# A change to a kernel

A Trainium2 kernel in Tile for eight cores. Each change is traced through the code before it is run; then its result is given, and at the end why.

## The inputs

From the reference program:

~~~python
kernel_name = 'mk_adj_preln_d1_adj_r2_890202'
_drawn_inputs = setup_float32
def setup_float32(seed: int=0):
    np.random.seed(seed)
    _w = jnp.asarray
    def _rec_inputs():
        import jax
        import jax.numpy as jnp
        _gk = jax.random.key(0)
        x = -0.0005207 + 1.001 * jax.random.normal(jax.random.fold_in(_gk, 1), (8192, 128), jnp.float32)
        _a = jax.random.bernoulli(jax.random.fold_in(_gk, 2), 0.000976562, (8192, 8192))
        _a = jnp.logical_or(_a, jnp.swapaxes(_a, -1, -2))
        _a = jnp.logical_or(_a, jnp.eye(8192, dtype=bool))
        _af = _a.astype(jnp.float32)
        _af = _af * jax.random.uniform(jax.random.fold_in(_gk, 3), (8192, 8192), jnp.float32, 0.05, 1)
        adj = _af
        return (x, adj)
    x, adj = _rec_inputs()
    def _L0_gnn_setup():
        import jax, jax.numpy as jnp
        import numpy as np
        N = 8192
        IN_DIM = 128
        OUT_DIM = 128
        def _message(X, A, W):
            deg = jnp.sum(A, axis=1, keepdims=True)
            A_norm = A / jnp.where(deg > 0, deg, 1.0)
            return A_norm @ X @ W
        key = jax.random.key(0)
        k1, k2, k3, k4 = jax.random.split(key, 4)
        X = jax.random.normal(k1, (N, IN_DIM), dtype=jnp.float32)
        A = jax.random.uniform(k2, (N, N), dtype=jnp.float32)
        W_in = jax.random.normal(k3, (IN_DIM, OUT_DIM), dtype=jnp.float32) / np.sqrt(IN_DIM)
        W_out = jax.random.normal(k4, (IN_DIM, OUT_DIM), dtype=jnp.float32) / np.sqrt(IN_DIM)
        return {'X': X, 'A': A, 'W_in': W_in, 'W_out': W_out}
    _L0_gnn_all = _L0_gnn_setup()
    _L0_gnn_in = {k: v for k, v in _L0_gnn_all.items() if k in ('W_in', 'W_out')}
    del _L0_gnn_all
    return {'x': x, 'adj': adj, 'L0_gnn_W_in': _L0_gnn_in['W_in'], 'L0_gnn_W_out': _L0_gnn_in['W_out']}
def setup_float32(seed=0):
    import zlib
    import numpy as np
    out = dict(_drawn_inputs(seed))
    spreads = {}
    factors = {}
    for name, (base, spread) in spreads.items():
        noise = np.random.default_rng([zlib.crc32(name.encode()), seed]).standard_normal(out[name].shape)
        drawn = base * np.exp(spread * noise) if base else spread * noise
        out[name] = jnp.asarray(drawn.astype(out[name].dtype))
    for name, factor in factors.items():
        out[name] = (out[name] * factor).astype(out[name].dtype)
    return out
def setup_inputs():
    return {k: jnp.asarray(v).astype(jnp.bfloat16) for k, v in setup_float32(0).items()}
~~~

## The kernel

This version passes the check below.

~~~python
import concourse.bass as bass
import concourse.tile as tile
from concourse import mybir
from concourse.masks import make_identity
from contextlib import ExitStack
FP32 = mybir.dt.float32
BF16 = mybir.dt.bfloat16
U32 = mybir.dt.uint32
ALU = mybir.AluOpType
ACTF = mybir.ActivationFunctionType
GROUPS = [list(range(8))]
EPS = 1e-5
W = 130
ZW = 260
RING = 6
def input_shard_spec():
    return {}
def kernel(tc, ins, outs):
    nc = tc.nc
    x, adj = ins["x"], ins["adj"]
    w_in, w_out = ins["L0_gnn_W_in"], ins["L0_gnn_W_out"]
    out = outs[0]
    with ExitStack() as es:
        const = es.enter_context(tc.tile_pool(name="const", bufs=1))
        lpool = es.enter_context(tc.tile_pool(name="lpool", bufs=RING))
        tpool = es.enter_context(tc.tile_pool(name="tpool", bufs=2))
        zpool = es.enter_context(tc.tile_pool(name="zpool", bufs=2))
        ps = es.enter_context(
            tc.tile_pool(name="ps", bufs=1, space=bass.MemoryType.PSUM)
        )
        pid = nc.sync.partition_id()
        xs = const.tile([128, 4, 256], BF16, name="xs")
        xv = x[:, :].rearrange("(g k c q s) d -> c g q k (s d)", g=4, k=4, c=8, s=2)
        for g in range(4):
            nc.sync.dma_start(
                out=xs[32 * g : 32 * g + 32, :, :],
                in_=xv[bass.ds(pid, 1), g, :, :, :].rearrange("o q k e -> (o q) k e"),
            )
        wi = const.tile([128, 128], BF16, name="wi")
        wo = const.tile([128, 128], BF16, name="wo")
        nc.scalar.dma_start(out=wi[:], in_=w_in[:, :])
        nc.scalar.dma_start(out=wo[:], in_=w_out[:, :])
        av = adj[:, :].rearrange(
            "(a t c r s) (g k j) -> c t k g r s a j", a=4, t=4, c=8, s=2, g=4, k=4
        )
        lt = {}
        def load(kp, t2):
            t = lpool.tile([128, 2, 4, 512], BF16, name="lt")
            lt[kp, t2] = t
            for g in range(4):
                nc.sync.dma_start(
                    out=t[32 * g : 32 * g + 32, :, :, :],
                    in_=av[bass.ds(pid, 1), t2, kp, g, :, :, :, :].rearrange(
                        "o r s a j -> (o r) s a j"
                    ),
                )
        gran = [(kp, t2) for kp in range(4) for t2 in range(4)]
        for n in range(2):
            load(*gran[n])
        ident = const.tile([128, 128], BF16, name="ident")
        make_identity(nc, ident[:])
        sel = const.tile([128, 4, 4, 32], BF16, name="sel")
        for g in range(4):
            nc.gpsimd.tensor_copy(
                sel[:, :, g, :], ident[:].rearrange("p (a r) -> p a r", a=4)
            )
        gall = const.tile([128, 4, 8, 2 * W], BF16, name="gall")
        zrecv = [const.tile([128, 8, ZW], BF16, name=f"zrecv{k}") for k in range(4)]
        oall = const.tile([128, 4, 8, 256], BF16, name="oall")
        cc = es.enter_context(
            tc.collective(
                replica_groups=GROUPS,
                shared_outs=[gall[:], *[z[:] for z in zrecv], oall[:]],
                sems=12,
            )
        )
        st = const.tile([128, 8, 6], FP32, name="st")
        mv = const.tile([128, 8, 2], FP32, name="mv")
        rstd = const.tile([128, 8], FP32, name="rstd")
        epst = const.tile([128, 1], FP32, name="epst")
        nc.gpsimd.memset(epst[:], EPS)
        hn = const.tile([128, 8, 128], BF16, name="hn")
        hT = const.tile([128, 8, 128], BF16, name="hT")
        h4 = const.tile([128, 4, 8, 128], BF16, name="h4")
        gmine = const.tile([128, 4, 2, W], BF16, name="gmine")
        nc.gpsimd.memset(gmine[:, :, :, 128:130], 1.0)
        def norm(kp):
            ts = (2 * kp, 2 * kp + 1)
            for t in ts:
                nc.vector.bn_stats(st[:, t, :], xs[:, kp, 128 * (t % 2) : 128 * (t % 2) + 128])
            for t in ts:
                nc.vector.bn_aggr(mv[:, t, :], st[:, t, :])
            rs = rstd[:, 2 * kp : 2 * kp + 2]
            nc.scalar.activation(
                rs, mv[:, 2 * kp : 2 * kp + 2, 1], ACTF.Sqrt, bias=epst[:]
            )
            nc.vector.reciprocal(rs, rs)
            for t in ts:
                nc.vector.tensor_scalar(
                    hn[:, t, :],
                    xs[:, kp, 128 * (t % 2) : 128 * (t % 2) + 128],
                    mv[:, t, 0:1],
                    rstd[:, t : t + 1],
                    op0=ALU.subtract,
                    op1=ALU.mult,
                )
        def project(kp):
            pt = ps.tile([128, 2, 128], BF16, name="y0")
            for s in range(2):
                nc.tensor.transpose(pt[:, s, :], hn[:, 2 * kp + s, :], ident[:])
            nc.vector.tensor_scalar(
                hT[:, 2 * kp : 2 * kp + 2, :], pt[:], 0.0, None, op0=ALU.max
            )
            pg = ps.tile([128, 2, 128], FP32, name="y1")
            for s in range(2):
                nc.tensor.matmul(
                    pg[:, s, :], lhsT=hT[:, 2 * kp + s, :], rhs=wi[:], start=True, stop=True
                )
            nc.vector.tensor_copy(gmine[:, kp, :, 0:128], pg[:])
            inc = cc.remote_dma_broadcast_einops(
                gall[:, kp, :, :],
                gmine[:, kp, :, :].rearrange("p s w -> p (s w)"),
                remote_sem=cc.sems[kp],
                repeat="R p f -> S p R f",
            )
            cc.wait_inc(cc.sems[kp], inc, acquire=[gall[:, kp, :, :]])
        def spread(kp):
            for a2 in range(2):
                ph = ps.tile([128, 2, 256], FP32, name=("y2", "m")[a2])
                for aa in range(2):
                    nc.tensor.matmul(
                        ph[:, aa, :],
                        lhsT=sel[:, 2 * a2 + aa, :, :].rearrange("p g r -> p (g r)"),
                        rhs=hn[:, 2 * kp : 2 * kp + 2, :].rearrange("p t d -> p (t d)"),
                        start=True,
                        stop=True,
                    )
                dst = h4[:, 2 * a2 : 2 * a2 + 2, 2 * kp : 2 * kp + 2, :].rearrange(
                    "p a t d -> p a (t d)"
                )
                nc.scalar.activation(dst, ph[:], ACTF.Relu)
        norm(0)
        project(0)
        spread(0)
        for n in range(2, 16):
            load(*gran[n])
        for kp in range(1, 4):
            norm(kp)
            project(kp)
            spread(kp)
        zb = {}
        tt = {}
        zs = {}
        yb = [None] * 3
        junk_a = const.tile([128, 1024], BF16, name="junk_a")
        junk_v = const.tile([128, 512], BF16, name="junk_v")
        xo = const.tile([128, 8, 128], FP32, name="xo")
        omine = const.tile([128, 4, 256], BF16, name="omine")
        def do_z(kp, t2):
            if t2 == 0:
                zb[kp] = [ps.tile([128, 512], FP32, name=f"z{g}") for g in range(4)]
                zs[kp] = zpool.tile([128, 8, ZW], BF16, name="zs")
            for s in range(2):
                for a in range(4):
                    for g in range(4):
                        nc.tensor.matmul(
                            zb[kp][g][:],
                            lhsT=h4[32 * g : 32 * g + 32, a, 2 * t2 + s, :],
                            rhs=lt[kp, t2][32 * g : 32 * g + 32, s, a, :],
                            start=(t2 == 0 and s == 0 and a == 0),
                            stop=(t2 == 3 and s == 1 and a == 3),
                            tile_position=(32 * g, 0),
                        )
            if t2 == 3:
                for g in range(4):
                    dst = zs[kp][:, :, 64 * g : 64 * g + 64]
                    src = zb[kp][g][:].rearrange("p (c j) -> p c j", c=8)
                    if g % 2:
                        nc.scalar.copy(dst, src)
                    else:
                        nc.vector.tensor_copy(dst, src)
        def do_t(kp, t2):
            if t2 == 0:
                tt[kp] = tpool.tile([128, 8, 1024, 2], BF16, name="tt")
            src = (
                lt[kp, t2][:]
                .rearrange("p s a j -> p (s a j)")
                .bitcast(U32)
                .rearrange("p (a b c) -> p b a c", a=8, b=8)
            )
            dst = (
                tt[kp][:]
                .rearrange("p b i s -> p (b i s)")
                .bitcast(U32)
                .rearrange("p (b t a r) -> p t b a r", b=8, t=4, a=8)
            )
            for b in range(0, 8, 4):
                nc.vector.transpose(dst[:, t2, b : b + 4, :, :], src[:, b : b + 4, :, :])
        def do_c(kp):
            cs = zs[kp][:].rearrange("p c w -> p (c w)").bitcast(FP32)
            for b in range(8):
                for s in range(2):
                    acc = cs[:, 130 * b + 128 + s : 130 * b + 129 + s]
                    if (2 * b + s) % 4 == 3:
                        nc.vector.scalar_tensor_tensor(
                            junk_v[:],
                            tt[kp][:, b, 0:512, s],
                            1.0,
                            tt[kp][:, b, 512:1024, s],
                            op0=ALU.mult,
                            op1=ALU.add,
                            accum_out=acc,
                        )
                    else:
                        nc.scalar.activation(
                            junk_a[:], tt[kp][:, b, :, s], ACTF.Copy, accum_out=acc
                        )
        def send_z(kp):
            inc = cc.remote_dma_broadcast_einops(
                zrecv[kp][:],
                zs[kp][:],
                remote_sem=cc.sems[4 + kp],
                rearrange="R p S f -> S p R f",
            )
            cc.wait_inc(cc.sems[4 + kp], inc, acquire=[zrecv[kp][:]])
        def do_y(kp, t2):
            if yb[0] is None:
                for i in range(3):
                    yb[i] = ps.tile([128, 3, 129], FP32, name=f"y{i}")
            for i in (2 * t2, 2 * t2 + 1):
                for b in range(8):
                    for s in range(2):
                        nc.tensor.matmul(
                            yb[i // 3][:, i % 3, :],
                            lhsT=tt[kp][:, b, 128 * i : 128 * i + 128, s],
                            rhs=gall[:, kp, b, s * W : s * W + 129],
                            start=(kp == 0 and b == 0 and s == 0 and i % 3 == 0),
                            stop=(kp == 3 and b == 7 and s == 1),
                            skip_group_check=True,
                        )
        def guarded_reciprocal(dst, src, name):
            ok = const.tile([128, 2], FP32, name=name)
            nc.vector.tensor_scalar(ok[:], src, 0.0, None, op0=ALU.is_gt)
            nc.vector.tensor_mul(dst, src, ok[:])
            nc.vector.tensor_scalar(
                ok[:], ok[:], -1.0, 1.0, op0=ALU.mult, op1=ALU.add
            )
            nc.vector.tensor_add(dst, dst, ok[:])
            nc.vector.reciprocal(dst, dst)
        def do_xo(kp):
            cdeg = const.tile([128, 2], FP32, name=f"cdeg{kp}")
            rc = const.tile([128, 2], FP32, name=f"rc{kp}")
            cr = zrecv[kp][:].rearrange("p c w -> p (c w)").bitcast(FP32)
            cr = cr.rearrange("p (c w) -> p w c", c=8)
            nc.vector.tensor_reduce(
                cdeg[:], cr[:, 128:130, :], axis=mybir.AxisListType.X, op=ALU.add
            )
            guarded_reciprocal(rc[:], cdeg[:], f"okc{kp}")
            pz = ps.tile([128, 2, 128], FP32, name="m")
            for s in range(2):
                for c in range(8):
                    nc.tensor.matmul(
                        pz[:, s, :],
                        lhsT=zrecv[kp][:, c, 0:256].rearrange("p (m s) -> p s m", s=2)[
                            :, s, :
                        ],
                        rhs=wo[:],
                        start=(c == 0),
                        stop=(c == 7),
                    )
            for s in range(2):
                nc.vector.scalar_tensor_tensor(
                    xo[:, 2 * kp + s, :],
                    pz[:, s, :],
                    rc[:, s : s + 1],
                    xs[:, kp, 128 * s : 128 * s + 128],
                    op0=ALU.mult,
                    op1=ALU.add,
                )
        ov = out[:, :].rearrange("(g k c q s) d -> k g q c (s d)", g=4, k=4, c=8, s=2)
        def finish(kp):
            rdeg = const.tile([128, 2], FP32, name=f"rdeg{kp}")
            rr = const.tile([128, 2], FP32, name=f"rr{kp}")
            for s in range(2):
                i = 2 * kp + s
                nc.vector.tensor_copy(rdeg[:, s : s + 1], yb[i // 3][:, i % 3, 128:129])
            guarded_reciprocal(rr[:], rdeg[:], f"okr{kp}")
            for s in range(2):
                i = 2 * kp + s
                nc.vector.scalar_tensor_tensor(
                    omine[:, kp, 128 * s : 128 * s + 128],
                    yb[i // 3][:, i % 3, 0:128],
                    rr[:, s : s + 1],
                    xo[:, i, :],
                    op0=ALU.mult,
                    op1=ALU.add,
                )
            inc = cc.remote_dma_broadcast_einops(
                oall[:, kp, :, :],
                omine[:, kp, :],
                remote_sem=cc.sems[8 + kp],
                repeat="R p f -> S p R f",
            )
            cc.wait_inc(cc.sems[8 + kp], inc, acquire=[oall[:, kp, :, :]])
            for g in range(4):
                (nc.sync if g % 2 else nc.scalar).dma_start(
                    out=ov[kp, g, :, :, :], in_=oall[32 * g : 32 * g + 32, kp, :, :]
                )
        def pairs(kp, t2s):
            for t2 in t2s:
                do_z(kp, t2)
                do_t(kp, t2)
        pairs(0, (0, 1))
        do_y(0, 0)
        do_y(0, 1)
        pairs(0, (2, 3))
        do_c(0)
        send_z(0)
        do_y(0, 2)
        do_y(0, 3)
        pairs(1, (0, 1))
        do_y(1, 0)
        do_y(1, 1)
        pairs(1, (2, 3))
        do_c(1)
        send_z(1)
        do_xo(0)
        do_y(1, 2)
        do_y(1, 3)
        pairs(2, (0, 1, 2, 3))
        do_c(2)
        send_z(2)
        do_xo(1)
        do_y(2, 0)
        pairs(3, (0, 1, 2))
        do_y(2, 1)
        do_xo(2)
        pairs(3, (3,))
        do_c(3)
        send_z(3)
        do_y(3, 0)
        finish(0)
        do_y(3, 1)
        finish(1)
        do_y(2, 2)
        do_y(3, 2)
        finish(2)
        do_y(2, 3)
        do_xo(3)
        do_y(3, 3)
        finish(3)
~~~

## The check

Each version is built for the chip and then run in the instruction-level simulator with its race detector on. The run must end, and the outputs must be finite and agree with the reference within bounds. A version can fail by a data race, a semaphore race, a deadlock, NaN or inf, wrong values, a read of memory that it has not written, or a refusal by the build. The simulator fills memory that was never written with NaN and refuses most reads of bytes that still belong to an earlier tile. Tile gives a tile its slot at its first write; tiles of one tag take their slots in the order in which the code first writes them, while other ready work may be reordered; a deadlock over slots is found when the kernel is built.

## Change 1, to the kernel above

~~~diff
--- before.py
+++ after.py
@@ -67,11 +67,13 @@
         gall = const.tile([128, 4, 8, 2 * W], BF16, name="gall")
         zrecv = [const.tile([128, 8, ZW], BF16, name=f"zrecv{k}") for k in range(4)]
         oall = const.tile([128, 4, 8, 256], BF16, name="oall")
+        c3 = const.tile([128, 8, 2, 2], FP32, name="c3")
+        c3recv = const.tile([128, 8, 2, 2], FP32, name="c3recv")
         cc = es.enter_context(
             tc.collective(
                 replica_groups=GROUPS,
-                shared_outs=[gall[:], *[z[:] for z in zrecv], oall[:]],
-                sems=12,
+                shared_outs=[gall[:], *[z[:] for z in zrecv], oall[:], c3recv[:]],
+                sems=13,
             )
         )
         st = const.tile([128, 8, 6], FP32, name="st")
@@ -84,39 +86,58 @@
         h4 = const.tile([128, 4, 8, 128], BF16, name="h4")
         gmine = const.tile([128, 4, 2, W], BF16, name="gmine")
         nc.gpsimd.memset(gmine[:, :, :, 128:130], 1.0)
-        def norm(kp):
-            ts = (2 * kp, 2 * kp + 1)
-            for t in ts:
-                nc.vector.bn_stats(st[:, t, :], xs[:, kp, 128 * (t % 2) : 128 * (t % 2) + 128])
-            for t in ts:
+        def stats(kp):
+            for t in (2 * kp, 2 * kp + 1):
+                d0 = 128 * (t % 2)
+                nc.vector.bn_stats(st[:, t, :], xs[:, kp, d0 : d0 + 128])
+            for t in (2 * kp, 2 * kp + 1):
                 nc.vector.bn_aggr(mv[:, t, :], st[:, t, :])
-            rs = rstd[:, 2 * kp : 2 * kp + 2]
+        def root(t0, t1):
             nc.scalar.activation(
-                rs, mv[:, 2 * kp : 2 * kp + 2, 1], ACTF.Sqrt, bias=epst[:]
-            )
-            nc.vector.reciprocal(rs, rs)
-            for t in ts:
+                rstd[:, t0:t1], mv[:, t0:t1, 1], ACTF.Sqrt, bias=epst[:]
+            )
+        def recip(t0, t1):
+            nc.vector.reciprocal(rstd[:, t0:t1], rstd[:, t0:t1])
+        def scale(kp):
+            for t in (2 * kp, 2 * kp + 1):
+                d0 = 128 * (t % 2)
                 nc.vector.tensor_scalar(
                     hn[:, t, :],
-                    xs[:, kp, 128 * (t % 2) : 128 * (t % 2) + 128],
+                    xs[:, kp, d0 : d0 + 128],
                     mv[:, t, 0:1],
                     rstd[:, t : t + 1],
                     op0=ALU.subtract,
                     op1=ALU.mult,
                 )
+        def spread(kp, a2):
+            ph = ps.tile([128, 2, 256], FP32, name=("y2", "m")[a2])
+            for aa in range(2):
+                nc.tensor.matmul(
+                    ph[:, aa, :],
+                    lhsT=sel[:, 2 * a2 + aa, :, :].rearrange("p g r -> p (g r)"),
+                    rhs=hn[:, 2 * kp : 2 * kp + 2, :].rearrange("p t d -> p (t d)"),
+                    start=True,
+                    stop=True,
+                )
+            dst = h4[:, 2 * a2 : 2 * a2 + 2, 2 * kp : 2 * kp + 2, :].rearrange(
+                "p a t d -> p a (t d)"
+            )
+            return dst, ph
         def project(kp):
             pt = ps.tile([128, 2, 128], BF16, name="y0")
             for s in range(2):
                 nc.tensor.transpose(pt[:, s, :], hn[:, 2 * kp + s, :], ident[:])
-            nc.vector.tensor_scalar(
-                hT[:, 2 * kp : 2 * kp + 2, :], pt[:], 0.0, None, op0=ALU.max
-            )
+            d0, p0 = spread(kp, 0)
+            d1, p1 = spread(kp, 1)
+            nc.scalar.activation(hT[:, 2 * kp : 2 * kp + 2, :], pt[:], ACTF.Relu)
+            nc.vector.tensor_scalar(d1, p1[:], 0.0, None, op0=ALU.max)
             pg = ps.tile([128, 2, 128], FP32, name="y1")
             for s in range(2):
                 nc.tensor.matmul(
                     pg[:, s, :], lhsT=hT[:, 2 * kp + s, :], rhs=wi[:], start=True, stop=True
                 )
-            nc.vector.tensor_copy(gmine[:, kp, :, 0:128], pg[:])
+            nc.scalar.copy(gmine[:, kp, :, 0:128], pg[:])
+            nc.scalar.activation(d0, p0[:], ACTF.Relu)
             inc = cc.remote_dma_broadcast_einops(
                 gall[:, kp, :, :],
                 gmine[:, kp, :, :].rearrange("p s w -> p (s w)"),
@@ -124,30 +145,8 @@
                 repeat="R p f -> S p R f",
             )
             cc.wait_inc(cc.sems[kp], inc, acquire=[gall[:, kp, :, :]])
-        def spread(kp):
-            for a2 in range(2):
-                ph = ps.tile([128, 2, 256], FP32, name=("y2", "m")[a2])
-                for aa in range(2):
-                    nc.tensor.matmul(
-                        ph[:, aa, :],
-                        lhsT=sel[:, 2 * a2 + aa, :, :].rearrange("p g r -> p (g r)"),
-                        rhs=hn[:, 2 * kp : 2 * kp + 2, :].rearrange("p t d -> p (t d)"),
-                        start=True,
-                        stop=True,
-                    )
-                dst = h4[:, 2 * a2 : 2 * a2 + 2, 2 * kp : 2 * kp + 2, :].rearrange(
-                    "p a t d -> p a (t d)"
-                )
-                nc.scalar.activation(dst, ph[:], ACTF.Relu)
-        norm(0)
-        project(0)
-        spread(0)
         for n in range(2, 16):
             load(*gran[n])
-        for kp in range(1, 4):
-            norm(kp)
-            project(kp)
-            spread(kp)
         zb = {}
         tt = {}
         zs = {}
@@ -156,6 +155,10 @@
         junk_v = const.tile([128, 512], BF16, name="junk_v")
         xo = const.tile([128, 8, 128], FP32, name="xo")
         omine = const.tile([128, 4, 256], BF16, name="omine")
+        slot_of = {0: (0, 0), 2: (0, 1), 3: (0, 2), 1: (1, 0), 4: (1, 1), 5: (1, 2), 6: (2, 0), 7: (2, 1)}
+        def y_of(i):
+            bank, slot = slot_of[i]
+            return yb[bank][:, slot, :]
         def do_z(kp, t2):
             if t2 == 0:
                 zb[kp] = [ps.tile([128, 512], FP32, name=f"z{g}") for g in range(4)]
@@ -171,14 +174,14 @@
                             stop=(t2 == 3 and s == 1 and a == 3),
                             tile_position=(32 * g, 0),
                         )
-            if t2 == 3:
-                for g in range(4):
-                    dst = zs[kp][:, :, 64 * g : 64 * g + 64]
-                    src = zb[kp][g][:].rearrange("p (c j) -> p c j", c=8)
-                    if g % 2:
-                        nc.scalar.copy(dst, src)
-                    else:
-                        nc.vector.tensor_copy(dst, src)
+        def evac_z(kp):
+            for g in range(4):
+                dst = zs[kp][:, :, 64 * g : 64 * g + 64]
+                src = zb[kp][g][:].rearrange("p (c j) -> p c j", c=8)
+                if g % 2:
+                    nc.scalar.copy(dst, src)
+                else:
+                    nc.vector.tensor_copy(dst, src)
         def do_t(kp, t2):
             if t2 == 0:
                 tt[kp] = tpool.tile([128, 8, 1024, 2], BF16, name="tt")
@@ -196,25 +199,44 @@
             )
             for b in range(0, 8, 4):
                 nc.vector.transpose(dst[:, t2, b : b + 4, :, :], src[:, b : b + 4, :, :])
-        def do_c(kp):
-            cs = zs[kp][:].rearrange("p c w -> p (c w)").bitcast(FP32)
+        def column_sums(kp, acc_of, i0, i1, on_dve):
+            half = (i1 - i0) // 2
             for b in range(8):
                 for s in range(2):
-                    acc = cs[:, 130 * b + 128 + s : 130 * b + 129 + s]
-                    if (2 * b + s) % 4 == 3:
+                    if 2 * b + s in on_dve:
                         nc.vector.scalar_tensor_tensor(
-                            junk_v[:],
-                            tt[kp][:, b, 0:512, s],
+                            junk_v[:, 0:half],
+                            tt[kp][:, b, i0 : i0 + half, s],
                             1.0,
-                            tt[kp][:, b, 512:1024, s],
+                            tt[kp][:, b, i0 + half : i1, s],
                             op0=ALU.mult,
                             op1=ALU.add,
-                            accum_out=acc,
+                            accum_out=acc_of(b, s),
                         )
                     else:
                         nc.scalar.activation(
-                            junk_a[:], tt[kp][:, b, :, s], ACTF.Copy, accum_out=acc
+                            junk_a[:, 0 : i1 - i0],
+                            tt[kp][:, b, i0:i1, s],
+                            ACTF.Copy,
+                            accum_out=acc_of(b, s),
                         )
+        def do_c(kp):
+            cs = zs[kp][:].rearrange("p c w -> p (c w)").bitcast(FP32)
+            column_sums(
+                kp,
+                lambda b, s: cs[:, 130 * b + 128 + s : 130 * b + 129 + s],
+                0,
+                1024,
+                (3, 7, 11, 15),
+            )
+        def do_c3(h):
+            column_sums(
+                3,
+                lambda b, s: c3[:, b, s, h : h + 1],
+                512 * h,
+                512 * h + 512,
+                (2, 5, 8, 11, 13, 15),
+            )
         def send_z(kp):
             inc = cc.remote_dma_broadcast_einops(
                 zrecv[kp][:],
@@ -223,6 +245,14 @@
                 rearrange="R p S f -> S p R f",
             )
             cc.wait_inc(cc.sems[4 + kp], inc, acquire=[zrecv[kp][:]])
+        def send_c3():
+            inc = cc.remote_dma_broadcast_einops(
+                c3recv[:].rearrange("p c s h -> p c (s h)"),
+                c3[:].rearrange("p c s h -> p c (s h)"),
+                remote_sem=cc.sems[12],
+                rearrange="R p S f -> S p R f",
+            )
+            cc.wait_inc(cc.sems[12], inc, acquire=[c3recv[:]])
         def do_y(kp, t2):
             if yb[0] is None:
                 for i in range(3):
@@ -231,31 +261,34 @@
                 for b in range(8):
                     for s in range(2):
                         nc.tensor.matmul(
-                            yb[i // 3][:, i % 3, :],
+                            y_of(i),
                             lhsT=tt[kp][:, b, 128 * i : 128 * i + 128, s],
                             rhs=gall[:, kp, b, s * W : s * W + 129],
-                            start=(kp == 0 and b == 0 and s == 0 and i % 3 == 0),
+                            start=(kp == 0 and b == 0 and s == 0 and slot_of[i][1] == 0),
                             stop=(kp == 3 and b == 7 and s == 1),
                             skip_group_check=True,
                         )
-        def guarded_reciprocal(dst, src, name):
-            ok = const.tile([128, 2], FP32, name=name)
-            nc.vector.tensor_scalar(ok[:], src, 0.0, None, op0=ALU.is_gt)
-            nc.vector.tensor_mul(dst, src, ok[:])
-            nc.vector.tensor_scalar(
-                ok[:], ok[:], -1.0, 1.0, op0=ALU.mult, op1=ALU.add
-            )
-            nc.vector.tensor_add(dst, dst, ok[:])
+        def guarded_reciprocal(dst, src, low):
+            nc.vector.tensor_scalar(low, src, 0.0, None, op0=ALU.is_le)
+            nc.vector.scalar_tensor_tensor(
+                dst, src, 0.0, low, op0=ALU.max, op1=ALU.add
+            )
             nc.vector.reciprocal(dst, dst)
+        rc = const.tile([128, 8], FP32, name="rc")
+        rr = const.tile([128, 8], FP32, name="rr")
+        low = const.tile([128, 8], FP32, name="low")
+        cdeg = const.tile([128, 8], FP32, name="cdeg")
+        def do_rc(kp):
+            two = slice(2 * kp, 2 * kp + 2)
+            if kp == 3:
+                cr, axis = c3recv[:].rearrange("p c s h -> p s c h"), mybir.AxisListType.XY
+            else:
+                cr = zrecv[kp][:].rearrange("p c w -> p (c w)").bitcast(FP32)
+                cr = cr.rearrange("p (c w) -> p w c", c=8)[:, 128:130, :]
+                axis = mybir.AxisListType.X
+            nc.vector.tensor_reduce(cdeg[:, two], cr, axis=axis, op=ALU.add)
+            guarded_reciprocal(rc[:, two], cdeg[:, two], low[:, two])
         def do_xo(kp):
-            cdeg = const.tile([128, 2], FP32, name=f"cdeg{kp}")
-            rc = const.tile([128, 2], FP32, name=f"rc{kp}")
-            cr = zrecv[kp][:].rearrange("p c w -> p (c w)").bitcast(FP32)
-            cr = cr.rearrange("p (c w) -> p w c", c=8)
-            nc.vector.tensor_reduce(
-                cdeg[:], cr[:, 128:130, :], axis=mybir.AxisListType.X, op=ALU.add
-            )
-            guarded_reciprocal(rc[:], cdeg[:], f"okc{kp}")
             pz = ps.tile([128, 2, 128], FP32, name="m")
             for s in range(2):
                 for c in range(8):
@@ -272,25 +305,30 @@
                 nc.vector.scalar_tensor_tensor(
                     xo[:, 2 * kp + s, :],
                     pz[:, s, :],
-                    rc[:, s : s + 1],
+                    rc[:, 2 * kp + s : 2 * kp + s + 1],
                     xs[:, kp, 128 * s : 128 * s + 128],
                     op0=ALU.mult,
                     op1=ALU.add,
                 )
         ov = out[:, :].rearrange("(g k c q s) d -> k g q c (s d)", g=4, k=4, c=8, s=2)
         def finish(kp):
-            rdeg = const.tile([128, 2], FP32, name=f"rdeg{kp}")
-            rr = const.tile([128, 2], FP32, name=f"rr{kp}")
-            for s in range(2):
-                i = 2 * kp + s
-                nc.vector.tensor_copy(rdeg[:, s : s + 1], yb[i // 3][:, i % 3, 128:129])
-            guarded_reciprocal(rr[:], rdeg[:], f"okr{kp}")
+            two = slice(2 * kp, 2 * kp + 2)
+            if kp == 0:
+                for i in range(2):
+                    guarded_reciprocal(
+                        rr[:, i : i + 1], y_of(i)[:, 128:129], low[:, i : i + 1]
+                    )
+            else:
+                bank, slot = slot_of[2 * kp]
+                guarded_reciprocal(
+                    rr[:, two], yb[bank][:, slot : slot + 2, 128], low[:, two]
+                )
             for s in range(2):
                 i = 2 * kp + s
                 nc.vector.scalar_tensor_tensor(
                     omine[:, kp, 128 * s : 128 * s + 128],
-                    yb[i // 3][:, i % 3, 0:128],
-                    rr[:, s : s + 1],
+                    y_of(i)[:, 0:128],
+                    rr[:, i : i + 1],
                     xo[:, i, :],
                     op0=ALU.mult,
                     op1=ALU.add,
@@ -306,46 +344,103 @@
                 (nc.sync if g % 2 else nc.scalar).dma_start(
                     out=ov[kp, g, :, :, :], in_=oall[32 * g : 32 * g + 32, kp, :, :]
                 )
-        def pairs(kp, t2s):
-            for t2 in t2s:
-                do_z(kp, t2)
-                do_t(kp, t2)
-        pairs(0, (0, 1))
+        es.enter_context(
+            tc.manual_schedule(
+                engines={
+                    mybir.EngineType.PE,
+                    mybir.EngineType.DVE,
+                    mybir.EngineType.Activation,
+                }
+            )
+        )
+        stats(0)
+        root(0, 2)
+        stats(1)
+        recip(0, 2)
+        scale(0)
+        stats(2)
+        stats(3)
+        root(2, 8)
+        recip(2, 8)
+        scale(1)
+        project(0)
+        do_z(0, 0)
+        scale(2)
+        do_t(0, 0)
+        project(1)
+        scale(3)
+        do_z(0, 1)
+        do_t(0, 1)
+        project(2)
+        project(3)
         do_y(0, 0)
         do_y(0, 1)
-        pairs(0, (2, 3))
+        do_t(0, 2)
+        do_t(0, 3)
+        do_z(0, 2)
+        do_z(0, 3)
+        evac_z(0)
         do_c(0)
         send_z(0)
         do_y(0, 2)
         do_y(0, 3)
-        pairs(1, (0, 1))
+        do_t(1, 0)
+        do_t(1, 1)
+        do_z(1, 0)
+        do_z(1, 1)
         do_y(1, 0)
         do_y(1, 1)
-        pairs(1, (2, 3))
+        do_t(1, 2)
+        do_t(1, 3)
+        do_z(1, 2)
+        do_z(1, 3)
+        evac_z(1)
         do_c(1)
         send_z(1)
-        do_xo(0)
         do_y(1, 2)
         do_y(1, 3)
-        pairs(2, (0, 1, 2, 3))
+        do_t(2, 0)
+        do_t(2, 1)
+        do_rc(0)
+        do_xo(0)
+        do_z(2, 0)
+        do_z(2, 1)
+        do_z(2, 2)
+        do_t(2, 2)
+        do_t(2, 3)
+        do_z(2, 3)
+        evac_z(2)
         do_c(2)
         send_z(2)
+        do_y(2, 0)
+        do_rc(1)
         do_xo(1)
-        do_y(2, 0)
-        pairs(3, (0, 1, 2))
+        do_t(3, 0)
+        do_t(3, 1)
+        do_c3(0)
+        do_z(3, 0)
+        do_z(3, 1)
+        do_t(3, 2)
+        do_z(3, 2)
         do_y(2, 1)
-        do_xo(2)
-        pairs(3, (3,))
-        do_c(3)
+        do_t(3, 3)
+        do_z(3, 3)
+        evac_z(3)
+        nc.gpsimd.memset(zs[3][:, :, 256:ZW], 0.0)
         send_z(3)
+        do_c3(1)
+        send_c3()
         do_y(3, 0)
         finish(0)
         do_y(3, 1)
         finish(1)
+        do_rc(2)
         do_y(2, 2)
+        do_xo(2)
         do_y(3, 2)
         finish(2)
         do_y(2, 3)
+        do_rc(3)
         do_xo(3)
         do_y(3, 3)
         finish(3)
~~~

### Trace

1. The hunks in order:
 - New tiles `c3` and `c3recv` [128,8,2,2] FP32; `c3recv` joins `shared_outs`; `sems=13`.
 - `norm` becomes `stats/root/recip/scale` (st, mv, rstd, hn). `spread` returns `(dst, ph)` and is called inside `project` (tags y2, m). hT and gmine move to ACT, and half of h4 moves to DVE.
 - Loads 2..15 now precede all projections in the code.
 - `slot_of`/`y_of` remap y groups to banks. `evac_z` leaves `do_z`.
 - `column_sums`, `do_c3`, `send_c3` (sem 12) and `do_rc` appear, and `do_c` is rewritten over `column_sums`. `guarded_reciprocal` is rewritten, with shared rc, rr, low, cdeg [128,8].
 - `finish` reads through `slot_of`.
 - `manual_schedule` fixes PE, DVE and ACT order. A Pool memset covers `zs[3]` columns 256:260.

2. Normalisation. `root(0, 2)` reads mv t=0,1, written by `stats(0)`. `root(2, 8)` follows `stats(1..3)`, so t=2..7 exist. `recip(2, 8)` precedes `scale(1)`. Scales 2 and 3 precede projects 2 and 3. Every hn, mv and rstd slice is written before its first read.

3. `project` under fixed order, with bufs=1 on y0, y1, y2, m. PE runs transposes (y0), spread (y2, m), then pg (y1). ACT runs hT, gmine copy, d0. DVE runs d1. Can project(1) block project(0)? Its y0 write waits for hT(0), which needs only the transposes. Its y2 write waits for d0(0), which follows the gmine copy, which follows pg(0), already earlier on PE. Its m write waits for d1(0), on DVE before `scale(2)`. There is no cycle.
 Shapes: d1 and p1 are [128,2,256]; pt and hT slices are [128,2,128]. ACT and VectorE may read PSUM at any dtype, as the Trainium skill's PSUM page states. The outputs are bf16 in SBUF.

4. h4 against `do_z`. `do_z(0,0)` reads t=0,1 (project 0); `do_z(0,1)` reads t=2,3 (project 1, just before it); `do_z(0,2)` and `do_z(0,3)` follow projects 2 and 3. In `project`, d0 takes a=0,1 and d1 takes a=2,3, so all four a are written.

5. The lt ring, RING=6. Granule 6 = (1,2) needs granule 0 released by `do_z(0,0)` and `do_t(0,0)`. Granule 15 = (3,3) needs granule 9 = (2,1), whose `do_z(2,1)` and `do_t(2,1)` lie well before `do_t(3,3)`. No engine asks for granule n before granule n-6 is consumed in its order.
 Could the projection broadcasts be stuck behind loads waiting for slots? The queue used by `remote_dma_broadcast_einops` is not printed. The three engines in the manual set exclude SP and Pool, and ready work there may pass a load without a slot. That closes it as far as the lines show; it remains a small exposure, because `do_y(0,0)` stands before `do_z(0,2)` on PE and needs the kp=0 broadcast.

6. tt, bufs=2. `do_t(2,0)` takes the slot of tt[0], whose readers are `do_c(0)` and `do_y(0,0..3)`, all earlier. `do_t(3,0)` takes the slot of tt[1], last read by `do_y(1,3)`, also earlier. The late `do_y(2,2)` and `do_y(2,3)` read tt[2], which no fifth tile displaces.

7. z tags and zs. `do_z(1,0)` rewrites z0..z3 after `evac_z(0)`; the same holds for kp 2 and 3. zs[2] needs zs[0] released by `send_z(0)`, which depends on evac_z(0) and do_c(0). zs[3] likewise needs `send_z(1)`.
 For kp=3 no column sum writes columns 256:260, yet `send_z(3)` sends all 260. `nc.gpsimd.memset(zs[3][:, :, 256:ZW], 0.0)` writes exactly those before the send. This is SBUF, so Pool is legal. NaN from unwritten bytes is closed.

8. y banks. yb is three [128,3,129] FP32 tiles, 1548 bytes each, within one 2 KiB bank. Starts occur for kp=0, b=0, s=0 and slot 0. Is slot 0 first in each bank?
 - Bank 0: i=0 in `do_y(0,0)`, then i=2,3 in `do_y(0,1)`.
 - Bank 1: i=1 in `do_y(0,0)`, then i=4,5 in `do_y(0,2)`.
 - Bank 2: i=6, then i=7 in `do_y(0,3)`.
 The slot-0 start clears the bank's bits before any neighbour opens, and neighbours then overwrite on clear bits in disjoint columns, the idiom the Trainium skill's PSUM page gives. No later start occurs. All 16 (kp,t2) calls are present, and kp=3 is last for each i: `do_y(2,1)` precedes `do_y(3,1)`, `do_y(2,2)` precedes `do_y(3,2)`, and `do_y(2,3)` precedes `do_y(3,3)`.

9. `finish`. kp=0 reads i=0 in bank 0 and i=1 in bank 1, one column at a time. kp=1 has `slot_of[2]=(0,1)`, slots 1:3, which are i=2,3. kp=2 has (1,1), i=4,5; kp=3 has (2,0), i=6,7. The mapping is right.
 PE's `do_y(3,1)` writes bank 0, which `finish(0)` reads on DVE; these are accesses of one Tile tensor, and Tile orders same-bank pairs between engines.

10. `guarded_reciprocal`. low = (src<=0); dst = max(src,0)+low; then reciprocal. For src=5: low 0, dst 5. For src=0: low 1, dst 1. This equals the old guard. One PSUM input at most, since low is SBUF. The column ranges of low are shared between `do_rc(kp)` and `finish(kp)`; both are on DVE and the reuse is tracked as an ordinary WAR/WAW dependency.

11. c3. `do_c3(0)` reads tt[3] i 0:512. The transpose destination has i = 256·t2 + 32·a + r, so `do_t(3,0)` and `do_t(3,1)` fill exactly that. `do_c3(1)` reads 512:1024 after `do_t(3,2)` and `do_t(3,3)`. Each of 16 (b,s) writes c3[:,b,s,h], so all 32 words are written. On DVE half=256: 0:256 plus 256:512, complete. junk_a needs 512 of 1024, junk_v 256 of 512.
 `send_c3` moves [128,8,4] with the same pattern as zs, under sem 12, index legal with 13. Is that sem shared? sems 0..3, 4..7, 8..11 and 12 are each incremented by one transfer, so no other increment can meet its wait. `acquire=[c3recv[:]]` covers the reader.
 `do_rc(3)` views it as p s c h and reduces XY, 8·2=16 values per s, into cdeg[:,6:8]. For kp<3 the view is [128,2,8] reduced on X. Values match the former sums.

12. xo and cross-core waits. `do_xo(0)` uses tag m after project(3)'s p1 was consumed. `do_rc(kp)` precedes `do_xo(kp)` and xo(kp) precedes finish(kp) everywhere. A wait for zrecv[kp] on PE or DVE always sits after the local work that feeds `send_z(kp)`, so no core withholds what another needs. The output DMAs on ACT in `finish(0)` wait for oall, and no ACT compute follows them: `do_c3(1)` and `evac_z(3)` are earlier.

13. Space. New tiles c3, c3recv, rc, rr, low, cdeg take 384 bytes of data, while the per-kp small tiles go. The growth is small.

14. Weighing. No fault was found. The riskiest new access is `send_z(3)` of the unsummed columns, closed by the Pool memset; next is the fixed PE order against broadcasts and loads, closed by steps 3, 5 and 6 apart from an unseen issuing queue. What is left is builder behaviour around `manual_schedule` and the 16-byte remote pieces, on which no printed line shows a refusal. The forecast is a pass.

Verdict before the run: it passes the check (chance of passing: 77 in 100).

### Result

The version passed the check.

## Why change 1 passed

A near version read memory that it had not written, or went out of bounds:

~~~text
concourse.bass_interp.WorkerFailure: Worker process crashed during simulation: 1 (exit code 1), 2 (exit code 1), 4 (exit code 1), 5 (exit code 1), 6 (exit code 1), 7 (exit code 1), 8 (exit code 1)
Worker 1 raised RuntimeError: Attempt to read data for sbuf tensor zs_1195 (id: 58) accessed memory that's potentially conflicting with
- zs_645 (line 165, id: 54)
(The other workers' errors are in this exception's `raised`, and on stderr.)
~~~

From that version to this one:

~~~diff
--- before.py
+++ after.py
@@ -427,4 +427,5 @@
         do_z(3, 3)
         evac_z(3)
+        nc.gpsimd.memset(zs[3][:, :, 256:ZW], 0.0)
         send_z(3)
         do_c3(1)
~~~

The tightest place is `send_z(3)`. Change 1 takes the kp=3 column sums out of `zs[3]`: `do_c3` writes `c3`, and `evac_z(3)` fills only four 64-column blocks, columns 0:256. `send_z(3)` still reads all of `zs[kp][:]`, 260 columns. `nc.gpsimd.memset(zs[3][:, :, 256:ZW], 0.0)` writes the other four columns, 256:260, in each of the eight 260-column groups of the tile, and Tile orders the send after it.

`zpool` has `bufs=2`, so kp=3 reuses the slot of kp=1. The near version differs by that memset alone. Its message, `zs_1195` conflicting with `zs_645`, does not name the kp values; the line that removes the fault writes only `zs[3]`, so `zs_1195` is `zs[3]`, and by the slot count `zs_645` is `zs[1]`, whose columns 256:260 `do_c(1)` had filled. The rule is in the stated check and the message: most reads of bytes that still belong to an earlier tile are refused, and the near version's send is one of them. In the original kernel, `do_c(3)` wrote those columns.

By the code, the stale words would land in `zrecv[3]` columns 256:260, which nothing reads: `do_xo(3)` takes 0:256 and `do_rc(3)` takes `c3recv`. Their effect on a chip was not run.

The trace in hindsight. The forecast was right. Step 7 decided it: no column sum writes 256:260 at kp=3, the send reads 260, and the memset fills the gap first.

Step 7 has one false phrase, "NaN from unwritten bytes is closed": by the step's own count the kp=3 tile reuses the kp=1 slot, so those bytes hold `zs[1]`'s sums, and the simulator refuses the read as an earlier tile's bytes.

Recounted and right: 384 bytes of small tiles, 1548 bytes per y tile, all 16 `do_y` calls, granules 6 and 15, 32 words of `c3`.

Step 5 rested on an unprinted broadcast queue, and step 14 on builder behaviour for `manual_schedule` and the 16-byte pieces. The pass settles both for the checker only.

To carry over. When a change moves part of a tile's producers to another buffer but leaves a whole-tile send, count the columns still written before that send, above all in a pool whose slots are reused.
